# A change to a kernel

A Trainium2 kernel in Tile. Each change is traced through the code before it is run; then its result is given, and at the end why.

## The inputs

The reference program's inputs, by name, type and shape:

~~~text
L0_attn_x: float32 [16, 512, 128]
L0_attn_Wq: float32 [128, 128]
L0_attn_bq: float32 [128]
L0_attn_Wk: float32 [128, 128]
L0_attn_bk: float32 [128]
L0_attn_Wv: float32 [128, 128]
L0_attn_bv: float32 [128]
L0_attn_Wo: float32 [128, 128]
L0_attn_bo: float32 [128]
L0_ffn_gate_w: float32 [8, 128]
L0_ffn_w1: float32 [8, 512, 128]
L0_ffn_w2: float32 [8, 128, 512]
L0_ffn_w3: float32 [8, 512, 128]
~~~

## The kernel

This version passes the check below. Parts that the changes do not touch are left out, as marked.

~~~python
import math
from contextlib import ExitStack
import concourse.bass as bass
import concourse.tile as tile
from concourse import mybir
from concourse._compat import with_exitstack
from concourse.masks import make_identity
F32 = mybir.dt.float32
F32R = mybir.dt.float32r
BF16 = mybir.dt.bfloat16
AF = mybir.ActivationFunctionType
ALU = mybir.AluOpType
AX = mybir.AxisListType
P = 128
NHEADS = 16
DK = 8
NG = 4
HR = 32
NPC = 3
HV = 32
GROUPS = (3, 4, 4, 3, 2)
SPG = max(GROUPS)
BIG = 3.0e38
LEAD = 20
LN_EPS = 1e-5
DEN_MIN = 1e-9
# ... lines 27 to 45 left out
):
    nc = tc.nc
    B, L, D = x.shape
    E, F = w1T.shape[1], w1T.shape[2]
    NT = L // P
    NFC = F // P
    SCALE = 1.0 / math.sqrt(DK)
    assert D == P and L == 512 and NT == 4
    const = ctx.enter_context(tc.tile_pool(name="const", bufs=1))
    work = ctx.enter_context(tc.tile_pool(name="work", bufs=2))
    small = ctx.enter_context(tc.tile_pool(name="small", bufs=2))
    ps = ctx.enter_context(tc.tile_pool(name="ps", bufs=1, space=bass.MemoryType.PSUM))
    group = ctx.enter_context(tc.tile_pool(name="group", bufs=3))
    dram = ctx.enter_context(tc.tile_pool(name="dram", bufs=2, space=bass.MemoryType.DRAM))
    banks = ps.tile([P, 8, 512], F32, name="banks")
    SCORES, MAXIMA, HIDDEN, ELSE, AV = 0, 2, 4, 6, 7
# ... lines 62 to 65 left out
    def age(*ks):
        return min(dealt[0] - freed[k] if k in freed else -1 for k in ks)
    def take(k):
        del freed[k]
        return k
    def release(*ks):
        for k in ks:
            assert k not in freed
            freed[k] = dealt[0]
    def take_pair(home):
        if shared[0] and (home != HIDDEN or AV in freed):
            home = max((SCORES, MAXIMA, HIDDEN), key=lambda k: age(k, k + 1))
        k = home
        return take(k), take(k + 1)
    def pair(ks):
        return banks[:, ks[0] : ks[1] + 1, :]
    def one(dtype=F32):
        def worth(k):
            return age(k, k ^ 1) - 800 if k < ELSE else min(age(k), 800)
        k = max((k for k in sorted(freed) if shared[0] or k >= ELSE), key=worth)
        held.append(take(k))
        bank = banks[:, k, :]
        return bank if dtype == F32 else bank.bitcast(dtype)
    def mm(out, lhsT, rhs, start=True, stop=True):
        nc.tensor.matmul(out, lhsT, rhs, start=start, stop=stop)
        dealt[0] += 2 * rhs.shape[-1]
    class Counted:
        ISSUE = 150
        walked = 0
        def __getattr__(self, name):
            op = getattr(nc.vector, name)
            def counted(*args, **kwargs):
                wide = max(a[:].free_size() for a in args if hasattr(a, "shape"))
                self.walked += wide + self.ISSUE
                return op(*args, **kwargs)
            return counted
    dve = Counted()
    def turned(out, src, identity):
        nc.tensor.transpose(out, src, identity)
        dealt[0] += P
    ident = const.tile([P, P], F32, name="ident")
    make_identity(nc, ident)
    xts = {}
    def load_x(b):
        xt = work.tile([P, NT, D], F32, tag="xt", name=f"xt{b}", bufs=3)
        nc.sync.dma_start(xt, x[b].rearrange("(p t) d -> p t d", t=NT))
        xts[b] = xt
    load_x(0)
    dense = const.tile([P, 4, D], F32, name="dense")
    for i, w in enumerate((wqT, wkT, wvT, woT)):
        nc.sync.dma_start(dense[:, i, :], w)
    gate = const.tile([P, E], F32, name="gate")
    nc.sync.dma_start(gate, gateT)
    bvb = const.tile([P, D], F32, name="bvb")
    nc.sync.dma_start(bvb, bv.partition_broadcast(P))
    bob = const.tile([P, D], F32, name="bob")
    nc.sync.dma_start(bob, bo.partition_broadcast(P))
    bqk = const.tile([P, 2], F32, name="bqk")
    for i, bias in enumerate((bq, bk)):
        nc.sync.dma_start(bqk[:, i : i + 1], bias.rearrange("(d o) -> d o", o=1))
    NOPS = 3
    qts, kts, mts = [], [], []
    for i in range(NOPS):
        qts.append(const.tile([P, 2, L], F32R, name=f"qt{i}"))
        kts.append(const.tile([P, 2, L], F32R, name=f"kt{i}"))
        mts.append(const.tile([P, 2, L], BF16, name=f"mt{i}"))
    ones_b = const.tile([P, P], BF16, name="ones_b")
    nc.gpsimd.memset(ones_b, 1.0)
    ident_b = const.tile([P, P], BF16, name="ident_b")
    dve.tensor_copy(ident_b, ident)
    keymask = const.tile([P, 1], F32, name="keymask")
# ... lines 137 to 139 left out
    for i in range(2):
        va = const.tile([P, NT, NHEADS, HV], F32, name=f"vaug{i}")
        nc.gpsimd.memset(va, 0.0)
        nc.gpsimd.memset(va[:, :, :, 16:18], 2.0)
        dve.tensor_scalar(
            va[:, 0, :, 17:18], va[:, 0, :, 17:18], keymask, None, ALU.mult
        )
        vaugs.append(va)
    revidx = const.tile([P, E], F32, name="revidx")
    for e in range(E):
        dve.memset(revidx[:, e : e + 1], float(E - e))
    mhalf = const.tile([P, NT], F32, name="mhalf")
    dve.memset(mhalf, -0.5)
    WROW = 2 * F + NFC * D
    wcat = dram.tile([E * P, WROW], F32, name="wcat")
    def concat_weights():
        rows = wcat.rearrange("(e p) c -> p e c", p=P)
        nc.sync.dma_start(rows[:, :, 0:F], w1T)
        nc.sync.dma_start(rows[:, :, F : 2 * F], w3T)
        nc.sync.dma_start(rows[:, :, 2 * F : WROW], w2T.rearrange("p e c d -> p e (c d)"))
    def tiles_of(cap):
        return 2 * cap // P + E - 1
    CAP = SPG * L
    JT = CAP // P
    KT = tiles_of(CAP)
    before = const.tile([P, P], F32, name="before")
    nc.gpsimd.memset(before, 1.0)
    nc.gpsimd.affine_select(
        before, before, pattern=[[1, P]], compare_op=ALU.is_gt, fill=0.0, base=0,
        channel_multiplier=-1,
    )
    zeros = const.tile([P, 512], F32, name="zeros")
    nc.gpsimd.memset(zeros, 0.0)
    ones = const.tile([P, P], F32, name="ones")
    nc.gpsimd.memset(ones, 1.0)
    ones8 = const.tile([P, E], F32, name="ones8")
    dve.memset(ones8, 1.0)
    zero8 = const.tile([P, E], F32, name="zero8")
    dve.memset(zero8, 0.0)
    edge = const.tile([P, JT], F32, name="edge")
    for j in range(JT):
        dve.memset(edge[:, j : j + 1], float(j * P))
    kidx = const.tile([P, KT], F32, name="kidx")
    for k in range(KT):
        dve.memset(kidx[:, k : k + 1], float(k))
    pidx_i = const.tile([P, 1], mybir.dt.int32, name="pidx_i")
    nc.gpsimd.iota(pidx_i, pattern=[[0, 1]], base=0, channel_multiplier=1)
    pidx = const.tile([P, 1], F32, name="pidx")
    dve.tensor_copy(pidx, pidx_i)
    def transposed(dst, src_tiles):
        for t, s in enumerate(src_tiles):
            turned(dst[:, t * P : (t + 1) * P], s, ident)
    def layernorm(dst, z, tag):
        st = small.tile([P, NT, 6], F32, tag="lnst", name=f"lnst{tag}")
        mv = small.tile([P, NT, 2], F32, tag="lnmv", name=f"lnmv{tag}")
        for t in range(NT):
            dve.bn_stats(st[:, t, :], z[:, t, :])
            if t % 2 == 1:
                yield None
        for t in range(NT):
            dve.bn_aggr(mv[:, t, :], st[:, t, :])
        rs = small.tile([P, NT], F32, tag="lnrs", name=f"lnrs{tag}")
        dve.tensor_scalar_add(rs, mv[:, :, 1], LN_EPS)
        nc.gpsimd.tensor_tensor(rs, rs, mhalf, ALU.pow)
        yield REST
        yield None
        off = small.tile([P, NT], F32, tag="lnoff", name=f"lnoff{tag}")
        dve.scalar_tensor_tensor(off, mv[:, :, 0], -1.0, rs, ALU.mult, ALU.mult)
        for t in range(NT):
            nc.scalar.activation(
                dst[:, t, :], z[:, t, :], AF.Identity, bias=off[:, t : t + 1],
                scale=rs[:, t : t + 1],
            )
    ONE = "one"
    PAIR = "pair"
    TURN = "turn"
    NOW = "now"
    POOL = "pool"
    REST = "rest"
    SCORE = 680
    qkrows, xTs, vas, xbs, nms, oTs = {}, {}, {}, {}, {}, {}
    def project(b):
        xt = xts[b]
        yield ONE
        pt = one()
        transposed(pt, [xt[:, t, :] for t in range(NT)])
        xT = work.tile([P, L], F32, tag="xT", name=f"xT{b}", bufs=3)
        nc.scalar.copy(xT, pt)
        xTs[b] = xT
        qkrows[b] = [
            dram.tile([NHEADS, HR, L], F32, tag=f"{n}row", name=f"{n}row{b}") for n in "qk"
        ]
        for i, rows in enumerate(qkrows[b]):
            yield ONE
            qk = one()
            mm(qk, dense[:, i, :], xT)
            hi = work.tile([P, L], F32R, tag=f"hi{i}", name=f"hi{i}_{b}", bufs=1)
            nc.scalar.activation(hi, qk, AF.Identity, bias=bqk[:, i : i + 1])
            lo = work.tile([P, L], F32R, tag=f"lo{i}", name=f"lo{i}_{b}", bufs=1)
# ... lines 239 to 243 left out
    def values(b):
        yield ONE
        xt, xT = xts.pop(b), xTs.pop(b)
        xb = work.tile([P, NT, D], F32, tag="xb", name=f"xb{b}", bufs=3)
# ... lines 248 to 265 left out
    def operands(b, half):
        return tuple(o[(2 * b + half) % NOPS] for o in (qts, kts, mts))
    def load_operands(b, half):
        for o, rows in zip(operands(b, half), qkrows[b]):
            nc.sync.dma_start(
                o.bitcast(F32),
                rows[8 * half : 8 * half + 8, :, :].rearrange("(s j) r l -> (j r) s l", j=4),
            )
    def maxima(b, n):
        half, s, t, m = n // 16, n // 8 % 2, n // 2 % 4, 1 - n % 2
        qt, kt, _ = operands(b, half)
        if n % 16 == 0:
            nms[b, half] = small.tile([P, NT, 2, 4], F32, tag="nm", name=f"nm{b}_{half}")
# ... lines 279 to 287 left out
    def reduce_maxima(ks, nm):
        dve.tensor_reduce(nm, pair(ks), AX.X, ALU.max, negate=True)
        release(*ks)
    def put_maxima(b, half):
        yield NOW
        nm = nms.pop((b, half)).rearrange("p t s j -> p t j s")
        pc = small.tile([P, NT, 4, NPC, 2], BF16, tag="pc", name=f"pc{b}_{half}")
        for r in range(NPC):
            dve.tensor_copy(pc[:, :, :, r, :], nm)
            if r < NPC - 1:
                rest = small.tile([P, NT, 4, 2], F32, tag="rest", name=f"rest{b}_{half}_{r}")
# ... lines 299 to 308 left out
        mT = work.tile([n, L], BF16, tag="mT", name=f"mT{b}_{half}", bufs=1)
# ... lines 310 to 321 left out
        for first in (True, False):
# ... lines 323 to 338 left out
    def exponentials(b, n, ks):
        ex = work.tile([P, 2, L], F32, tag="ex", name=f"ex{b}_{n}", bufs=4)
        nc.scalar.activation(ex, pair(ks), AF.Exp, scale=SCALE)
        release(*ks)
        exs[b, n] = ex
    def weighted(b, n):
# ... lines 345 to 352 left out
        if c == NT - 1:
            oT = work.tile([P, L], F32, tag="oT", name=f"oT{b}_{g}", bufs=5)
            nc.scalar.copy(oT, av)
            oTs[b, g] = oT
    def after_attention(b, grp):
        at = work.tile([P, NT, D], F32, tag="at", name=f"at{b}", bufs=1)
        aw = work.tile([P, NT, NHEADS, 18], F32, tag="aw", name=f"aw{b}", bufs=1)
        for t in range(NT):
            yield ONE
            po = one()
            transposed(po, [oTs[b, g][:, t * P : (t + 1) * P] for g in range(NG)])
            nc.scalar.copy(aw[:, t, :, :], po.rearrange("p (h r) -> p h r", r=HV)[:, :, 0:18])
        yield None
        n = NT * NHEADS
        heads = aw.rearrange("p t h r -> p (t h) r")
        dve.scalar_tensor_tensor(
            heads[:, :, 17], heads[:, :, 16], DEN_MIN, heads[:, :, 17], ALU.mult, ALU.max
        )
        den = small.tile([P, n, 2], F32, tag="den", name=f"den{b}")
        dve.reciprocal(den, heads[:, :, 16:18])
        yield None
        both = work.tile([P, n, 2, DK], F32, tag="both", name=f"both{b}", bufs=1)
        dve.tensor_tensor(
            both,
            heads[:, :, 0:16].rearrange("p h (s d) -> p h s d", d=DK),
            den.unsqueeze(3).to_broadcast([P, n, 2, DK]),
            ALU.mult,
        )
        nc.gpsimd.tensor_tensor(
            at.rearrange("p t (h d) -> p (t h) d", d=DK), both[:, :, 0, :], both[:, :, 1, :], ALU.add
        )
        yield None
        yield ONE
        pa = one()
        transposed(pa, [at[:, t, :] for t in range(NT)])
        aT = work.tile([P, L], F32, tag="aT", name=f"aT{b}", bufs=1)
        nc.scalar.copy(aT, pa)
        yield ONE
        pa = one()
        for t in range(NT):
            mm(pa[:, t * D : (t + 1) * D], aT[:, t * P : (t + 1) * P], dense[:, 3, :])
        z = work.tile([P, NT, D], F32, tag="z", name=f"z{b}")
        dve.tensor_tensor(
            z, pa.rearrange("p (t d) -> p t d", d=D), xbs.pop(b), ALU.add
        )
        yield None
        x1 = work.tile([P, NT, D], F32, tag="x1", name=f"x1_{b}")
        yield from layernorm(x1, z, f"a{b}")
        nc.sync.dma_start(grp.x1[b - grp.first], x1.rearrange("p t d -> p (t d)"))
        yield ONE
        px = one()
        transposed(px, [x1[:, t, :] for t in range(NT)])
        x1T = work.tile([P, L], F32, tag="x1T", name=f"x1T{b}", bufs=1)
        nc.scalar.copy(x1T, px)
        yield from route(b, x1, x1T, grp)
        if b == grp.first + grp.size - 1:
            yield None
            yield from plan(grp)
            ready.append(grp)
    class Group:
        def __init__(self, g):
            self.g, self.size, self.first = g, GROUPS[g], sum(GROUPS[:g])
            self.cap = self.size * L
            self.tiles = tiles_of(self.cap)
            self.puts = f"puts{g}"
            self.xg = xgs[g % 2][0 : E * self.cap, :]
            self.yg = dram.tile([KT * P, D], F32, tag="yg", name=f"yg{g}")[0 : self.tiles * P, :]
            self.x1 = dram.tile([SPG, P, NT * D], F32, tag="x1d", name=f"x1d{g}", bufs=3)
            self.wts = group.tile([P, SPG, 2, NT], F32, tag="wts", name=f"wts{g}")
            self.rank = group.tile([P, SPG, 2, NT], F32, tag="rk", name=f"rk{g}")
            self.oh = group.tile([P, SPG, 2 * NT, E], F32, tag="oh", name=f"oh{g}")
            self.count = zero8
            self.last = False
    xgs = []
    for i in range(2):
        xgs.append(dram.tile([E * CAP, D], F32, name=f"xg{i}", bufs=1))
    CLEARS = 8
    def clear(i, part):
        rows = E * CAP // CLEARS
        wide = rows * D // P
        nc.sync.dma_start(
            xgs[i][part * rows : (part + 1) * rows, :]
            .rearrange("(p r) d -> p (r d)", p=P).rearrange("p (n c) -> p n c", c=512),
            zeros.unsqueeze(1).to_broadcast([P, wide // 512, 512]),
        )
    def route(b, x1, x1T, grp):
        i = b - grp.first
        yield ONE
        pg = one()
        for t in range(NT):
            mm(pg[:, t * E : (t + 1) * E], x1T[:, t * P : (t + 1) * P], gate)
        lg = small.tile([P, 2, NT, E], F32, tag="lg", name=f"lg{b}")
        nc.scalar.copy(lg[:, 0, :, :], pg[:, 0 : NT * E].rearrange("p (t e) -> p t e", e=E))
        mx = small.tile([P, 2, NT], F32, tag="mx", name=f"mx{b}")
        oh = grp.oh[:, i, :, :].rearrange("p (s t) e -> p s t e", s=2)
        ix = small.tile([P, 2, NT], F32, tag="ix", name=f"ix{b}")
        wide = [P, NT, E]
        for s in range(2):
            yield None
            if s == 1:
                dve.scalar_tensor_tensor(
                    lg[:, 1, :, :], oh[:, 0, :, :], -BIG, lg[:, 0, :, :], ALU.mult, ALU.add
                )
            dve.tensor_reduce(mx[:, s, :], lg[:, s, :, :], AX.X, ALU.max)
            eq = small.tile(wide, F32, tag="eq", name=f"eq{b}_{s}")
            dve.tensor_tensor(
                eq, lg[:, s, :, :], mx[:, s, :].unsqueeze(2).to_broadcast(wide), ALU.is_equal
            )
            dve.tensor_tensor(eq, eq, revidx.unsqueeze(1).to_broadcast(wide), ALU.mult)
            dve.tensor_reduce(ix[:, s, :], eq, AX.X, ALU.max)
            dve.tensor_tensor(
                oh[:, s, :, :], eq, ix[:, s, :].unsqueeze(2).to_broadcast(wide), ALU.is_equal
            )
        yield None
        ab = small.tile(wide, F32, tag="ab", name=f"ab{b}")
        dve.scalar_tensor_tensor(
            ab, lg[:, 0, :, :], -1.0, lg[:, 0, :, :], ALU.mult, ALU.max
        )
        fac = small.tile([P, 2, NT, E], F32, tag="fac", name=f"fac{b}")
        for s in range(2):
            dve.tensor_tensor(
                fac[:, s, :, :], ab, mx[:, s, :].unsqueeze(2).to_broadcast(wide), ALU.max
            )
        yield None
        dif = small.tile([P, 2 * NT, E], F32, tag="dif", name=f"dif{b}")
        dve.tensor_tensor(
            dif,
            mx.rearrange("p s t -> p (s t)").unsqueeze(2).to_broadcast([P, 2 * NT, E]),
            lg.rearrange("p s t e -> p (s t) e"),
            ALU.subtract,
        )
        keep = small.tile([P, 2 * NT, E], F32, tag="keep", name=f"keep{b}")
        dve.scalar_tensor_tensor(
            keep, fac.rearrange("p s t e -> p (s t) e"), JITTER2, dif, ALU.mult, ALU.is_ge
        )
        ez = small.tile([P, 2 * NT, E], F32, tag="ez", name=f"ez{b}")
# ... lines 489 to 491 left out
        sm = small.tile([P, 2 * NT], F32, tag="sm", name=f"sm{b}")
# ... lines 493 to 501 left out
        sel = small.tile(wide, F32, tag="sel", name=f"sel{b}")
# ... lines 503 to 509 left out
        pre = small.tile([P, 2, NT, E], F32, tag="pre", name=f"pre{b}")
        nc.scalar.copy(pre, pk[:, 0 : 2 * n].rearrange("p (s t e) -> p s t e", s=2, e=E))
        yield None
        rank = small.tile([P, NT + 1, E], F32, tag="rank", name=f"rank{b}")
        dve.tensor_copy(rank[:, 0, :], grp.count)
        for t in range(NT):
            dve.tensor_tensor(
                rank[:, t + 1, :], rank[:, t, :], pre[:, 1, t, :], ALU.add
            )
        grp.count = rank[:, NT, :]
        full = small.tile(wide, F32, tag="full", name=f"full{b}")
        dve.tensor_tensor(
            full, rank[:, 0:NT, :], pre[:, 0, :, :], ALU.add
        )
        yield None
        own = small.tile([P, 2, NT, E], F32, tag="own", name=f"own{b}")
        for s in range(2):
            dve.tensor_tensor(own[:, s, :, :], oh[:, s, :, :], full, ALU.mult)
        dve.tensor_reduce(grp.rank[:, i, :, :], own, AX.X, ALU.add)
        slot = small.tile([P, 2, NT], F32, tag="slot", name=f"slot{b}")
        dve.tensor_scalar(
            slot, ix, -float(grp.cap), float(E * grp.cap), ALU.mult, ALU.add
        )
        sloti = small.tile([P, 2, NT], mybir.dt.int32, tag="sloti", name=f"sloti{b}")
        dve.tensor_tensor(sloti, slot, grp.rank[:, i, :, :], ALU.add)
        for t in range(NT):
            for s in range(2):
                yield POOL
                put = nc.gpsimd.indirect_dma_start(
                    out=grp.xg, out_offset=bass.IndirectOffsetOnAxis(ap=sloti[:, s, t : t + 1], axis=0),
                    in_=x1[:, t, :], in_offset=None,
                    bounds_check=E * grp.cap - 1, oob_is_err=True,
                )
                tc.declare_no_dep(put.ins, group=grp.puts, reason="rows of different tokens")
                tc.add_to_no_dep_group(grp.puts, put.ins)
    def plan(grp):
        g, I32 = grp.g, mybir.dt.int32
        JT, KT = grp.cap // P, grp.tiles
        full = small.tile([P, E, JT], F32, tag="pl_full", name=f"pl_full{g}")
        dve.tensor_tensor(
            full, grp.count.unsqueeze(2).to_broadcast([P, E, JT]),
            edge[:, 0:JT].unsqueeze(1).to_broadcast([P, E, JT]), ALU.is_gt,
        )
        num = small.tile([P, E], F32, tag="pl_num", name=f"pl_num{g}")
        dve.tensor_reduce(num, full, AX.X, ALU.add)
        end = small.tile([P, E], F32, tag="pl_end", name=f"pl_end{g}")
        dve.tensor_tensor_scan(end, ones8, num, 0.0, ALU.mult, ALU.add)
        yield None
        past = small.tile([P, KT, E], F32, tag="pl_past", name=f"pl_past{g}")
        wide = [P, KT, E]
        dve.tensor_tensor(
            past, kidx[:, 0:KT].unsqueeze(2).to_broadcast(wide), end.unsqueeze(1).to_broadcast(wide), ALU.is_ge
        )
        ek = small.tile([P, KT], F32, tag="pl_ek", name=f"pl_ek{g}")
        dve.tensor_reduce(ek, past, AX.X, ALU.add)
        dve.tensor_tensor(past, past, num.unsqueeze(1).to_broadcast(wide), ALU.mult)
        jk = small.tile([P, KT], F32, tag="pl_jk", name=f"pl_jk{g}")
        dve.tensor_reduce(jk, past, AX.X, ALU.add)
        dve.tensor_tensor(jk, kidx[:, 0:KT], jk, ALU.subtract)
        yield None
        dve.tensor_scalar_min(ek, ek, float(E - 1))
        dve.tensor_scalar_min(jk, jk, float(JT - 1))
        grp.rows = group.tile([P, 2 * KT], I32, tag="rows", name=f"rows{g}")
        rows = grp.rows.rearrange("p (k s) -> p k s", s=2)
        dve.tensor_scalar_mul(rows[:, :, 0], ek, float(P))
        dve.tensor_scalar_mul(jk, jk, float(P))
        dve.scalar_tensor_tensor(rows[:, :, 1], ek, float(grp.cap), jk, ALU.mult, ALU.add)
        first = small.tile([P, E], F32, tag="pl_first", name=f"pl_first{g}")
        dve.tensor_tensor(first, end, num, ALU.subtract)
        dve.tensor_scalar_mul(first, first, float(P))
        n = grp.size * 2 * NT
        yield None
        base = small.tile([P, n, E], F32, tag="pl_base", name=f"pl_base{g}")
        dve.tensor_tensor(
            base, grp.oh[:, 0 : grp.size, :, :].rearrange("p i q e -> p (i q) e"),
            first.unsqueeze(1).to_broadcast([P, n, E]), ALU.mult,
        )
        back = small.tile([P, n], F32, tag="pl_back", name=f"pl_back{g}")
        dve.tensor_reduce(back, base, AX.X, ALU.add)
        grp.yrow = group.tile([P, SPG, 2, NT], I32, tag="yrow", name=f"yrow{g}")
        dve.tensor_tensor(
            grp.yrow[:, 0 : grp.size, :, :].rearrange("p i s t -> p (i s t)"), back,
            grp.rank[:, 0 : grp.size, :, :].rearrange("p i s t -> p (i s t)"), ALU.add,
        )
    FETCHES = 4
    def fetch(grp, k):
        g = grp.g
        ws = work.tile([P, WROW], F32, tag="ws", name=f"ws{g}_{k}", bufs=6)
        if k % FETCHES == 0:
            why = "plan() clamps both"
            n = min(2 * FETCHES, 2 * (grp.tiles - k))
            _, at = nc.values_load_multi_w_load_instructions(
                grp.rows[0:1, 2 * k : 2 * k + n], engines=[mybir.EngineType.SP], min_val=0,
                max_val=E * CAP, skip_runtime_bounds_check_because=why,
            )
            grp.at = [
                nc.s_assert_within(
                    r, 0, (E * grp.cap - P) if i % 2 else (E - 1) * P,
                    skip_runtime_bounds_check_because=why,
                )
                for i, r in enumerate(at)
            ]
        wat, xat = grp.at[k % FETCHES * 2 : k % FETCHES * 2 + 2]
        nc.sync.dma_start(ws, wcat[bass.ds(wat, P), :])
        xs = work.tile([P, D], F32, tag="xs", name=f"xs{g}_{k}", bufs=3)
        nc.sync.dma_start(xs, grp.xg[bass.ds(xat, P), :])
        return ws, xs
    def experts(grp):
        g, KT = grp.g, grp.tiles
        got, xsTs, hTs = {}, {}, {}
        def up(k, s, ks):
            for c in range(NFC):
                if c == NFC // 2:
                    yield None
                f = s * F + c * P
                mm(banks[:, ks[s], c * P : (c + 1) * P], got[k][0][:, f : f + P], xsTs[k])
        def activate(k, ks):
            th = work.tile([P, 512], F32, tag="th", name=f"th{g}_{k}", bufs=2)
            nc.scalar.activation(th, banks[:, ks[0], :], AF.Tanh, scale=0.5)
            hT = work.tile([P, 512], F32, tag="hT", name=f"hT{g}_{k}", bufs=3)
            def before():
                dve.scalar_tensor_tensor(th, th, 1.0, banks[:, ks[0], :], ALU.add, ALU.mult)
                release(ks[0])
            def beside():
                dve.tensor_tensor(hT, th, banks[:, ks[1], :], ALU.mult)
                release(ks[1])
                hTs[k] = hT
            late.append(before)
            return beside
        def down_and_turn(j, k):
            pt = one()
            yx = work.tile([P, 2, D], F32, tag="yx", name=f"yx{g}_{k}", bufs=4)
            lo, hi = 0 if j >= 0 else 1, 2 if k < KT else 1
            if k < KT:
                turned(pt[:, D : 2 * D], got[k][1], ident)
                xsTs[k] = yx[:, 1, :]
            if j >= 0:
                while j not in hTs:
                    late.pop(0)()
                ws, hT = got.pop(j)[0], hTs.pop(j)
                for c in range(NFC):
                    mm(
                        pt[:, 0:D], hT[:, c * P : (c + 1) * P],
                        ws[:, 2 * F + c * D : 2 * F + (c + 1) * D],
                        start=(c == 0), stop=(c == NFC - 1),
                    )
            nc.scalar.copy(
                yx[:, lo:hi, :], pt[:, lo * D : hi * D].rearrange("p (s d) -> p s d", d=D)
            )
            if j >= 0:
                nc.sync.dma_start(grp.yg[j * P : (j + 1) * P, :], yx[:, 0, :])
        for k in range(AHEAD):
            got[k] = fetch(grp, k)
        for _ in range(WAIT):
            yield TURN
        yield ONE
        down_and_turn(-1, 0)
        for k in range(KT + 2):
            grp.last = k >= KT - 1
            if k < KT:
                yield PAIR
                ks = take_pair(HIDDEN)
                yield from up(k, 0, ks)
                beside = activate(k, ks)
            if k > 1 or k + 1 < KT:
                yield ONE
                down_and_turn(k - 2, k + 1)
            if k < KT:
                yield None
                yield from up(k, 1, ks)
                late.append(beside)
                if k + AHEAD < KT:
                    got[k + AHEAD] = fetch(grp, k + AHEAD)
    def finish(grp, i):
        b = grp.first + i
        yt = work.tile([P, 2, NT, D], F32, tag="yt", name=f"yt{b}", bufs=1)
        for t in range(NT):
            for s in range(2):
                yield POOL
                nc.gpsimd.indirect_dma_start(
                    out=yt[:, s, t, :], out_offset=None, in_=grp.yg,
                    in_offset=bass.IndirectOffsetOnAxis(ap=grp.yrow[:, i, s, t : t + 1], axis=0),
                    bounds_check=grp.tiles * P - 1, oob_is_err=True,
                )
        for _ in range(spare[0]):
            yield REST
        xr = work.tile([P, NT, D], F32, tag="xr", name=f"xr{b}", bufs=1)
        nc.sync.dma_start(xr.rearrange("p t d -> p (t d)"), grp.x1[i])
        z = work.tile([P, NT, D], F32, tag="z", name=f"z2_{b}")
        for t in range(NT):
            w = grp.wts[:, i, :, t : t + 1]
            dve.scalar_tensor_tensor(
                z[:, t, :], yt[:, 0, t, :], w[:, 0, :], xr[:, t, :], ALU.mult, ALU.add
            )
            dve.scalar_tensor_tensor(
                z[:, t, :], yt[:, 1, t, :], w[:, 1, :], z[:, t, :], ALU.mult, ALU.add
            )
            if t % 2 == 1:
                yield None
        y = work.tile([P, NT, D], F32, tag="y", name=f"y{b}", bufs=1)
        yield from layernorm(y, z, f"f{b}")
        nc.sync.dma_start(out[b].rearrange("(p t) d -> p t d", t=NT), y)
    ready, finishing, late = [], [], []
    spare = [3]
    UNITS = 32
    FULL = 2400
    EASE = 2300
    PATIENCE = 3
    WAIT = 8
    AHEAD = 3
    CHAIN = 32
    BASE = 1450
    TILE = 12 * 2 * P + P
    grps, active, begun, finals, running = {}, [], {}, [], []
    class Steps:
        def __init__(self, gen):
            self.gen, self.last = gen, None
            self.more()
        def of(self, grp):
            self.grp, self.left = grp, grp.tiles * TILE
            after = grp.first + grp.size + (GROUPS[grp.g + 1] if grp.g + 1 < len(GROUPS) else 0)
            self.until = UNITS * after + CHAIN + WAIT - 2
            return self
        def more(self):
            self.need = next(self.gen, "end")
            while held:
                release(held.pop())
            return self.need != "end"
    def start(turn, gen):
        begun.setdefault(turn, []).append(gen)
    def call(f, *args):
        yield None
        f(*args)
    for b in range(B):
        at = UNITS * b
        if b > 0:
            start(at - UNITS + 5, call(load_operands, b, 0))
# ... lines 747 to 758 left out
    def everything():
        for gen in (project(0),):
# ... lines 761 to 765 left out
        turn, last_final, carry, served = -LEAD, -UNITS, 0, dve.walked
        end = UNITS * B
        while turn < end + 2 or active or running or finishing or ready or late:
# ... lines 769 to 778 left out
            if ahead:
                pm = maxima(*divmod(turn + LEAD, UNITS))
            if now:
                exponentials(b, n, next(unit))
            if ahead:
                reduce_maxima(*pm)
                if (turn + LEAD) % 16 == 15:
                    gen = put_maxima((turn + LEAD) // UNITS, (turn + LEAD) % UNITS // 16)
                    active.insert(0, Steps(gen))
            while late:
                late.pop(0)()
            active.extend(Steps(gen) for gen in begun.pop(turn, []))
            if n == 2 and 0 < b <= B:
                g = next(g for g in range(len(GROUPS)) if b <= sum(GROUPS[: g + 1]))
                if g not in grps:
                    grps[g] = Group(g)
                active.append(Steps(after_attention(b - 1, grps[g])))
            if finishing and (turn - last_final >= UNITS - 16 or turn >= end):
                if not any(gen in active for gen in finals):
                    finals.append(Steps(finishing.pop(0)))
                    active.append(finals[-1])
                    last_final = turn
            if ready and all(gen.grp.last for gen in running) and len(running) < 2:
                grp = ready.pop(0)
                running.append(Steps(experts(grp)).of(grp))
            gen = next((gen for gen in active if gen.need == ONE), None)
            order = [gen] if gen else []
            order += [gen for gen in active if gen.need != ONE]
            put = None
            for gen in order:
                if gen.need == POOL and put:
                    continue
                if gen.last is None:
                    gen.last = turn
                if gen.need in (ONE, NOW, POOL, REST) or dve.walked - served < FULL or turn >= end or turn - gen.last > PATIENCE:
                    gen.last, put = turn, put or gen.need == POOL
                    if not gen.more():
                        active.remove(gen)
            if n % 2 == 1 and 1 < turn <= end + 1:
                weighted(*divmod(turn - 3, UNITS))
            for gen in running:
                if gen.need == TURN:
                    gen.more()
            if running:
                gen = running[0]
                goal = gen.left / max(gen.until - turn, 1)
                if turn >= end and gen.grp.g == len(GROUPS) - 1:
                    goal = TILE // 2
                    spare[0] = 6 if finishing else 0
                elif turn < end:
                    goal += BASE
                carry += goal
            else:
                carry = 0
            while running and dealt[0] - before_turn < carry:
                gen, at = running[0], dealt[0]
                if gen.need == TURN:
# ... lines 836 to 849 left out
def kernel(**inputs):
# ... lines 851 to 853 left out
    def lay(a, *perm):
        a = np.asarray(a)
        return np.ascontiguousarray(a.transpose(perm) if perm else a)
    g = {k: np.asarray(v) for k, v in inputs.items()}
    E, F, D = g["L0_ffn_w1"].shape
# ... lines 859 to 871 left out
    for name, a in laid.items():
        arrays[f"in_{name}"] = a
        args.append(
            nc.dram_tensor(f"in_{name}", a.shape, mybir.dt.from_np(a.dtype), kind="ExternalInput").ap()
        )
    args.append(nc.dram_tensor("out_0", laid["x"].shape, F32, kind="ExternalOutput").ap())
# ... lines 878 to 882 left out
~~~

## The check

Each version is built for the chip and then run in the instruction-level simulator with its race detector on. The run must end, and the outputs must be finite and agree with the reference within bounds. A version can fail by a data race, a semaphore race, a deadlock, NaN or inf, wrong values, a read of memory that it has not written, or a refusal by the build. The simulator fills memory that was never written with NaN and refuses most reads of bytes that still belong to an earlier tile. Tile gives a tile its slot at its first write; tiles of one tag take their slots in the order in which the code first writes them, while other ready work may be reordered; a deadlock over slots is found when the kernel is built. The race detector takes semaphore waits and drains, with what follows from them, as order. Queue order serves between TensorE's matmuls and transposes, except in the row-tile case below; on another engine it does not order a compute instruction's write after an earlier compute instruction's read, whatever the distance. It also counts as data races, when nothing orders them, two engines on one PSUM bank and 32-partition quadrant, reads included; two matmuls from different row tiles of one tiling mode into one bank and quadrant; and two Pool instructions in which different Q7 cores both read or both write the same 16 partitions, the cores being counted from each operand's start partition. A wait on an engine's compute instruction covers its earlier compute instructions. Most reads of SBUF or PSUM bytes last written under another tensor's name are refused, padding included.

## Change 1, to the kernel above

~~~diff
--- before.py
+++ after.py
@@ -162,13 +162,14 @@
     CAP = SPG * L
     JT = CAP // P
     KT = tiles_of(CAP)
+    ZW = 520
     before = const.tile([P, P], F32, name="before")
     nc.gpsimd.memset(before, 1.0)
     nc.gpsimd.affine_select(
         before, before, pattern=[[1, P]], compare_op=ALU.is_gt, fill=0.0, base=0,
         channel_multiplier=-1,
     )
-    zeros = const.tile([P, 512], F32, name="zeros")
+    zeros = const.tile([P, ZW], F32, name="zeros")
     nc.gpsimd.memset(zeros, 0.0)
     ones = const.tile([P, P], F32, name="ones")
     nc.gpsimd.memset(ones, 1.0)
@@ -189,6 +190,17 @@
     def transposed(dst, src_tiles):
         for t, s in enumerate(src_tiles):
             turned(dst[:, t * P : (t + 1) * P], s, ident)
+    XW = D + 2
+    YROWS = SPG * NT * P * 2
+    token = const.tile([P, SPG, NT], F32, name="token")
+    dve.tensor_scalar_mul(token[:, 0, 0:1], pidx, float(2 * NT))
+    for t in range(1, NT):
+        dve.tensor_scalar_add(token[:, 0, t : t + 1], token[:, 0, 0:1], float(2 * t))
+    for i in range(1, SPG):
+        dve.tensor_scalar_add(token[:, i, :], token[:, 0, :], float(i * P * NT * 2))
+    nobody = const.tile([P, 2], F32, name="nobody")
+    dve.tensor_scalar_add(nobody[:, 0:1], pidx, float(YROWS))
+    dve.tensor_scalar_mul(nobody[:, 1:2], nobody[:, 0:1], -1.0)
     def layernorm(dst, z, tag):
         st = small.tile([P, NT, 6], F32, tag="lnst", name=f"lnst{tag}")
         mv = small.tile([P, NT, 2], F32, tag="lnmv", name=f"lnmv{tag}")
@@ -207,14 +219,14 @@
         dve.scalar_tensor_tensor(off, mv[:, :, 0], -1.0, rs, ALU.mult, ALU.mult)
         for t in range(NT):
             nc.scalar.activation(
-                dst[:, t, :], z[:, t, :], AF.Identity, bias=off[:, t : t + 1],
+                dst[:, t, 0:D], z[:, t, :], AF.Identity, bias=off[:, t : t + 1],
                 scale=rs[:, t : t + 1],
             )
     ONE = "one"
     PAIR = "pair"
     TURN = "turn"
+    POOL = "pool"
     NOW = "now"
-    POOL = "pool"
     REST = "rest"
     SCORE = 680
     qkrows, xTs, vas, xbs, nms, oTs = {}, {}, {}, {}, {}, {}
@@ -396,12 +408,15 @@
             z, pa.rearrange("p (t d) -> p t d", d=D), xbs.pop(b), ALU.add
         )
         yield None
-        x1 = work.tile([P, NT, D], F32, tag="x1", name=f"x1_{b}")
+        x1 = work.tile([P, NT, XW], F32, tag="x1", name=f"x1_{b}")
+        nc.gpsimd.tensor_copy(x1[:, :, D], token[:, b - grp.first, :])
         yield from layernorm(x1, z, f"a{b}")
-        nc.sync.dma_start(grp.x1[b - grp.first], x1.rearrange("p t d -> p (t d)"))
+        nc.sync.dma_start(
+            grp.x1[b - grp.first].rearrange("p (t d) -> p t d", d=D), x1[:, :, 0:D]
+        )
         yield ONE
         px = one()
-        transposed(px, [x1[:, t, :] for t in range(NT)])
+        transposed(px, [x1[:, t, 0:D] for t in range(NT)])
         x1T = work.tile([P, L], F32, tag="x1T", name=f"x1T{b}", bufs=1)
         nc.scalar.copy(x1T, px)
         yield from route(b, x1, x1T, grp)
@@ -415,25 +430,24 @@
             self.cap = self.size * L
             self.tiles = tiles_of(self.cap)
             self.puts = f"puts{g}"
+            self.gets = f"gets{g}"
             self.xg = xgs[g % 2][0 : E * self.cap, :]
-            self.yg = dram.tile([KT * P, D], F32, tag="yg", name=f"yg{g}")[0 : self.tiles * P, :]
+            self.yd = dram.tile([YROWS + P, D], F32, tag="yd", name=f"yd{g}")
             self.x1 = dram.tile([SPG, P, NT * D], F32, tag="x1d", name=f"x1d{g}", bufs=3)
             self.wts = group.tile([P, SPG, 2, NT], F32, tag="wts", name=f"wts{g}")
-            self.rank = group.tile([P, SPG, 2, NT], F32, tag="rk", name=f"rk{g}")
-            self.oh = group.tile([P, SPG, 2 * NT, E], F32, tag="oh", name=f"oh{g}")
             self.count = zero8
             self.last = False
     xgs = []
     for i in range(2):
-        xgs.append(dram.tile([E * CAP, D], F32, name=f"xg{i}", bufs=1))
+        xgs.append(dram.tile([E * CAP, XW], F32, name=f"xg{i}", bufs=1))
     CLEARS = 8
     def clear(i, part):
         rows = E * CAP // CLEARS
-        wide = rows * D // P
+        wide = rows * XW // P
         nc.sync.dma_start(
             xgs[i][part * rows : (part + 1) * rows, :]
-            .rearrange("(p r) d -> p (r d)", p=P).rearrange("p (n c) -> p n c", c=512),
-            zeros.unsqueeze(1).to_broadcast([P, wide // 512, 512]),
+            .rearrange("(p r) d -> p (r d)", p=P).rearrange("p (n c) -> p n c", c=ZW),
+            zeros.unsqueeze(1).to_broadcast([P, wide // ZW, ZW]),
         )
     def route(b, x1, x1T, grp):
         i = b - grp.first
@@ -444,7 +458,7 @@
         lg = small.tile([P, 2, NT, E], F32, tag="lg", name=f"lg{b}")
         nc.scalar.copy(lg[:, 0, :, :], pg[:, 0 : NT * E].rearrange("p (t e) -> p t e", e=E))
         mx = small.tile([P, 2, NT], F32, tag="mx", name=f"mx{b}")
-        oh = grp.oh[:, i, :, :].rearrange("p (s t) e -> p s t e", s=2)
+        oh = small.tile([P, 2, NT, E], F32, tag="oh", name=f"oh{b}")
         ix = small.tile([P, 2, NT], F32, tag="ix", name=f"ix{b}")
         wide = [P, NT, E]
         for s in range(2):
@@ -464,6 +478,7 @@
                 oh[:, s, :, :], eq, ix[:, s, :].unsqueeze(2).to_broadcast(wide), ALU.is_equal
             )
         yield None
+        nc.gpsimd.tensor_copy(x1[:, :, D + 1], ix[:, 0, :])
         ab = small.tile(wide, F32, tag="ab", name=f"ab{b}")
         dve.scalar_tensor_tensor(
             ab, lg[:, 0, :, :], -1.0, lg[:, 0, :, :], ALU.mult, ALU.max
@@ -525,13 +540,14 @@
         own = small.tile([P, 2, NT, E], F32, tag="own", name=f"own{b}")
         for s in range(2):
             dve.tensor_tensor(own[:, s, :, :], oh[:, s, :, :], full, ALU.mult)
-        dve.tensor_reduce(grp.rank[:, i, :, :], own, AX.X, ALU.add)
+        rk = small.tile([P, 2, NT], F32, tag="rk", name=f"rk{b}")
+        dve.tensor_reduce(rk, own, AX.X, ALU.add)
         slot = small.tile([P, 2, NT], F32, tag="slot", name=f"slot{b}")
         dve.tensor_scalar(
             slot, ix, -float(grp.cap), float(E * grp.cap), ALU.mult, ALU.add
         )
         sloti = small.tile([P, 2, NT], mybir.dt.int32, tag="sloti", name=f"sloti{b}")
-        dve.tensor_tensor(sloti, slot, grp.rank[:, i, :, :], ALU.add)
+        dve.tensor_tensor(sloti, slot, rk, ALU.add)
         for t in range(NT):
             for s in range(2):
                 yield POOL
@@ -562,34 +578,34 @@
         )
         ek = small.tile([P, KT], F32, tag="pl_ek", name=f"pl_ek{g}")
         dve.tensor_reduce(ek, past, AX.X, ALU.add)
+        step = small.tile([P, E], F32, tag="pl_step", name=f"pl_step{g}")
+        dve.tensor_scalar_mul(step, grp.count, -1.0)
+        dve.tensor_tensor(step[:, 0 : E - 1], step[:, 0 : E - 1], grp.count[:, 1:E], ALU.add)
+        steps = small.tile([P, KT, E], F32, tag="pl_steps", name=f"pl_steps{g}", bufs=1)
+        dve.tensor_tensor(steps, past, step.unsqueeze(1).to_broadcast(wide), ALU.mult)
+        own = small.tile([P, KT], F32, tag="pl_own", name=f"pl_own{g}")
+        dve.tensor_reduce(own, steps, AX.X, ALU.add)
+        yield None
         dve.tensor_tensor(past, past, num.unsqueeze(1).to_broadcast(wide), ALU.mult)
         jk = small.tile([P, KT], F32, tag="pl_jk", name=f"pl_jk{g}")
         dve.tensor_reduce(jk, past, AX.X, ALU.add)
         dve.tensor_tensor(jk, kidx[:, 0:KT], jk, ALU.subtract)
-        yield None
         dve.tensor_scalar_min(ek, ek, float(E - 1))
         dve.tensor_scalar_min(jk, jk, float(JT - 1))
+        yield None
         grp.rows = group.tile([P, 2 * KT], I32, tag="rows", name=f"rows{g}")
         rows = grp.rows.rearrange("p (k s) -> p k s", s=2)
         dve.tensor_scalar_mul(rows[:, :, 0], ek, float(P))
         dve.tensor_scalar_mul(jk, jk, float(P))
         dve.scalar_tensor_tensor(rows[:, :, 1], ek, float(grp.cap), jk, ALU.mult, ALU.add)
-        first = small.tile([P, E], F32, tag="pl_first", name=f"pl_first{g}")
-        dve.tensor_tensor(first, end, num, ALU.subtract)
-        dve.tensor_scalar_mul(first, first, float(P))
-        n = grp.size * 2 * NT
-        yield None
-        base = small.tile([P, n, E], F32, tag="pl_base", name=f"pl_base{g}")
-        dve.tensor_tensor(
-            base, grp.oh[:, 0 : grp.size, :, :].rearrange("p i q e -> p (i q) e"),
-            first.unsqueeze(1).to_broadcast([P, n, E]), ALU.mult,
-        )
-        back = small.tile([P, n], F32, tag="pl_back", name=f"pl_back{g}")
-        dve.tensor_reduce(back, base, AX.X, ALU.add)
-        grp.yrow = group.tile([P, SPG, 2, NT], I32, tag="yrow", name=f"yrow{g}")
-        dve.tensor_tensor(
-            grp.yrow[:, 0 : grp.size, :, :].rearrange("p i s t -> p (i s t)"), back,
-            grp.rank[:, 0 : grp.size, :, :].rearrange("p i s t -> p (i s t)"), ALU.add,
+        dve.tensor_scalar_add(jk, jk, pidx)
+        grp.mark = group.tile([P, 3, KT], F32, tag="mark", name=f"mark{g}")
+        dve.tensor_scalar(grp.mark[:, 0, :], ek, -1.0, float(E), ALU.mult, ALU.add)
+        dve.scalar_tensor_tensor(
+            grp.mark[:, 1, :], own, grp.count[:, 0:1], jk, ALU.add, ALU.is_gt
+        )
+        dve.tensor_scalar(
+            grp.mark[:, 2, :], grp.mark[:, 1, :], nobody[:, 1:2], nobody[:, 0:1], ALU.mult, ALU.add
         )
     FETCHES = 4
     def fetch(grp, k):
@@ -611,12 +627,12 @@
             ]
         wat, xat = grp.at[k % FETCHES * 2 : k % FETCHES * 2 + 2]
         nc.sync.dma_start(ws, wcat[bass.ds(wat, P), :])
-        xs = work.tile([P, D], F32, tag="xs", name=f"xs{g}_{k}", bufs=3)
+        xs = work.tile([P, XW], F32, tag="xs", name=f"xs{g}_{k}", bufs=3)
         nc.sync.dma_start(xs, grp.xg[bass.ds(xat, P), :])
         return ws, xs
     def experts(grp):
         g, KT = grp.g, grp.tiles
-        got, xsTs, hTs = {}, {}, {}
+        got, xsTs, hTs, tos = {}, {}, {}, {}
         def up(k, s, ks):
             for c in range(NFC):
                 if c == NFC // 2:
@@ -641,8 +657,19 @@
             yx = work.tile([P, 2, D], F32, tag="yx", name=f"yx{g}_{k}", bufs=4)
             lo, hi = 0 if j >= 0 else 1, 2 if k < KT else 1
             if k < KT:
-                turned(pt[:, D : 2 * D], got[k][1], ident)
+                xs = got[k][1]
+                turned(pt[:, D : 2 * D], xs[:, 0:D], ident)
                 xsTs[k] = yx[:, 1, :]
+                to = small.tile([P, 1], F32, tag="to", name=f"to{g}_{k}", bufs=4)
+                mark = grp.mark[:, :, k : k + 1]
+                nc.gpsimd.tensor_scalar(
+                    to, xs[:, D + 1 : D + 2], mark[:, 0, :], xs[:, D : D + 1],
+                    ALU.is_equal, ALU.add,
+                )
+                tos[k] = small.tile([P, 1], mybir.dt.int32, tag="toi", name=f"toi{g}_{k}", bufs=4)
+                nc.gpsimd.tensor_scalar(
+                    tos[k], to, mark[:, 1, :], mark[:, 2, :], ALU.mult, ALU.add
+                )
             if j >= 0:
                 while j not in hTs:
                     late.pop(0)()
@@ -657,7 +684,13 @@
                 yx[:, lo:hi, :], pt[:, lo * D : hi * D].rearrange("p (s d) -> p s d", d=D)
             )
             if j >= 0:
-                nc.sync.dma_start(grp.yg[j * P : (j + 1) * P, :], yx[:, 0, :])
+                get = nc.gpsimd.indirect_dma_start(
+                    out=grp.yd, out_offset=bass.IndirectOffsetOnAxis(ap=tos.pop(j), axis=0),
+                    in_=yx[:, 0, :], in_offset=None,
+                    bounds_check=YROWS + P - 1, oob_is_err=True,
+                )
+                tc.declare_no_dep(get.ins, group=grp.gets, reason="rows of different slots")
+                tc.add_to_no_dep_group(grp.gets, get.ins)
         for k in range(AHEAD):
             got[k] = fetch(grp, k)
         for _ in range(WAIT):
@@ -682,27 +715,24 @@
                     got[k + AHEAD] = fetch(grp, k + AHEAD)
     def finish(grp, i):
         b = grp.first + i
-        yt = work.tile([P, 2, NT, D], F32, tag="yt", name=f"yt{b}", bufs=1)
-        for t in range(NT):
-            for s in range(2):
-                yield POOL
-                nc.gpsimd.indirect_dma_start(
-                    out=yt[:, s, t, :], out_offset=None, in_=grp.yg,
-                    in_offset=bass.IndirectOffsetOnAxis(ap=grp.yrow[:, i, s, t : t + 1], axis=0),
-                    bounds_check=grp.tiles * P - 1, oob_is_err=True,
-                )
+        n = P * NT * 2
+        yt = work.tile([P, NT, 2, D], F32, tag="yt", name=f"yt{b}", bufs=1)
+        nc.sync.dma_start(
+            yt, grp.yd[i * n : (i + 1) * n, :].rearrange("(p t s) d -> p t s d", t=NT, s=2)
+        )
+        xr = work.tile([P, NT, D], F32, tag="xr", name=f"xr{b}", bufs=1)
+        nc.sync.dma_start(xr.rearrange("p t d -> p (t d)"), grp.x1[i])
         for _ in range(spare[0]):
             yield REST
-        xr = work.tile([P, NT, D], F32, tag="xr", name=f"xr{b}", bufs=1)
-        nc.sync.dma_start(xr.rearrange("p t d -> p (t d)"), grp.x1[i])
+        yield None
         z = work.tile([P, NT, D], F32, tag="z", name=f"z2_{b}")
         for t in range(NT):
             w = grp.wts[:, i, :, t : t + 1]
             dve.scalar_tensor_tensor(
-                z[:, t, :], yt[:, 0, t, :], w[:, 0, :], xr[:, t, :], ALU.mult, ALU.add
+                z[:, t, :], yt[:, t, 1, :], w[:, 0, :], xr[:, t, :], ALU.mult, ALU.add
             )
             dve.scalar_tensor_tensor(
-                z[:, t, :], yt[:, 1, t, :], w[:, 1, :], z[:, t, :], ALU.mult, ALU.add
+                z[:, t, :], yt[:, t, 0, :], w[:, 1, :], z[:, t, :], ALU.mult, ALU.add
             )
             if t % 2 == 1:
                 yield None
@@ -722,8 +752,8 @@
     TILE = 12 * 2 * P + P
     grps, active, begun, finals, running = {}, [], {}, [], []
     class Steps:
-        def __init__(self, gen):
-            self.gen, self.last = gen, None
+        def __init__(self, gen, urgent=False):
+            self.gen, self.urgent, self.last = gen, urgent, None
             self.more()
         def of(self, grp):
             self.grp, self.left = grp, grp.tiles * TILE
@@ -792,8 +822,8 @@
                 g = next(g for g in range(len(GROUPS)) if b <= sum(GROUPS[: g + 1]))
                 if g not in grps:
                     grps[g] = Group(g)
-                active.append(Steps(after_attention(b - 1, grps[g])))
-            if finishing and (turn - last_final >= UNITS - 16 or turn >= end):
+                active.append(Steps(after_attention(b - 1, grps[g]), urgent=b == sum(GROUPS[: g + 1])))
+            if finishing and (turn - last_final >= UNITS - 10 or turn >= end):
                 if not any(gen in active for gen in finals):
                     finals.append(Steps(finishing.pop(0)))
                     active.append(finals[-1])
@@ -804,14 +834,17 @@
             gen = next((gen for gen in active if gen.need == ONE), None)
             order = [gen] if gen else []
             order += [gen for gen in active if gen.need != ONE]
-            put = None
+            put = False
             for gen in order:
                 if gen.need == POOL and put:
                     continue
                 if gen.last is None:
                     gen.last = turn
-                if gen.need in (ONE, NOW, POOL, REST) or dve.walked - served < FULL or turn >= end or turn - gen.last > PATIENCE:
-                    gen.last, put = turn, put or gen.need == POOL
+                free = dve.walked - served < FULL or turn >= end
+                late_by = turn - gen.last - (1 if gen.urgent else PATIENCE)
+                if gen.need in (ONE, NOW, POOL, REST) or free or late_by > 0:
+                    put = put or gen.need == POOL
+                    gen.last = turn
                     if not gen.more():
                         active.remove(gen)
             if n % 2 == 1 and 1 < turn <= end + 1:
~~~

### Trace

1. The hunks, in order.
- `ZW = 520`; `zeros` becomes [128, 520].
- New: `XW = 130`, `YROWS = 4096`, constants `token` [128,4,4] and `nobody` [128,2].
- `layernorm` writes `dst[:, t, 0:D]`; `POOL` moves up a line.
- `x1` becomes [128,4,130]; Pool copies `token` into column 128; its store and transposes read `0:D`.
- `Group`: `yg`, `rank`, `oh` go; DRAM tag `yd` [4224,128] and no-dep group `gets` arrive; `xg` rows and `clear` widen.
- `route`: `oh`, `rk` move to `small`; Pool copies `ix[:, 0, :]` into column 129.
- `plan`: `step`, `steps`, `own`, `grp.mark` replace `yrow`.
- `fetch`: `xs` is [128,130].
- `down_and_turn`: two Pool `tensor_scalar`s (tags `to`, `toi`, 4 slots); an indirect scatter into `yd` replaces the plain store.
- `finish`: one plain load of `yt` [128,4,2,128]; `xr` loads earlier.
- Scheduling: `urgent`, `UNITS - 10`.

2. `clear`, with E = 8 (an input shape; `ones8` and `zero8` carry it): rows = 8·2048/8 = 2048, wide = 2048·130/128 = 2080 = 4·520. The rearrange divides, and all 130 columns of `xg` get zeros. The calls of `clear` are left out.

3. Is every column of `x1` written before `in_=x1[:, t, :]`? Columns 0..127 come from `layernorm`, 128 from the `token` copy, 129 from the `ix` copy, which stands after the `s` loop and before the puts. All 130 are written under the name `x1_b`. Both Pool copies are SBUF fp32 starting at partition 0, so each core keeps its own 16 partitions.

4. Row numbers. `token[p, i, t] = 1024·i + 8p + 2t`. `finish` reads `(p t s)` from `i·1024`, so row 1024i + 8p + 2t + s matches. `mark[:, 0]` = E − ek, and `ix` = E − e through `revidx`, so `is_equal` gives 1 when the tile's expert is the token's first choice. That result lands at s = 1, and `finish` pairs `yt[:, t, 1, :]` with `w[:, 0, :]`. The second choice lands at s = 0 with `w[:, 1, :]`. The largest row is 3072 + 1016 + 6 + 1 = 4095, below `YROWS`.

5. Valid rows. `step[e] = count[e+1] − count[e]` for e < 7, `step[7] = −count[7]`. `steps` is formed before `past` is multiplied by `num`. The sum telescopes: `own + count[0] = count[ek]`, and 0 when all eight entries of `past` are 1. `mark[:, 1]` = (that count > 128·jk + p). Example: count 390, num 4; tile jk = 3 covers ranks 384..511, so p = 0..5 are valid. `mark[:, 2]` is 0 for valid rows and 4096 + p otherwise. Stale `xg` rows are finite, so `to·0` is 0. The lines that form `pre` are left out.

6. Does `finish` read unwritten `yd` bytes? Each token has two slots, each valid in exactly one tile, so rows 0..1024·size − 1 are all written under `yd{g}`. Rows 4096..4223 are never read.

7. Slots of `toi`. Calls run (−1,0), (−2,1), (−1,2), (0,3), (1,4). In (0,3) `tos[3]` is written with 0, 1, 2 live: four slots, which `bufs=4` supplies, and `tos.pop(0)` follows. In (1,4) the slot of `tos[0]` returns once scatter 0 is complete, and scatter 0 is already issued. The last calls, up to (KT−1, KT+2), only pop. When `grp.last` is set three are live, leaving one for the next group's (−1,0). The rest of the `running` loop is left out.

8. Slots of `wts` with finals 22 turns apart. Group 1 has `until` = 32·11 + 38 = 390, so its finals start near 390, 412, 434, 456. `wts4` is written after turn 482. This comes after the reads that free the slot, if the experts keep to `until`. `grp.count` is read two yields later than before; `rank` has two slots and the following route is a batch away.

9. Operands of the two Pool `tensor_scalar`s: SBUF only, fp32 pointer scalars, partition 0, values up to 4223 exact in fp32. Whether GpSimd takes `is_equal` or an int32 output there, the Trainium skill does not say. That stays a possibility of refusal, not a finding. SBUF use falls overall: `oh`, `rk` and `yrow` leave the three-slot `group` pool.

10. Indices inside one scatter. The Trainium skill, "DMA: Bandwidth & Descriptors", requires unique destination indices within one DMA. Valid rows differ by token and choice, and spare rows are 4096 + p. This holds.

11. Do two scatters write the same row? Group 0: cap 1536, tiles = 24 + 7 = 31. The used tiles number Σ ceil(count/128), between 24 and 31. Every tile past the used ones has `mark[:, 1]` = 0 and writes all of rows 4096..4223. The last used tile writes 4096 + p for its empty partitions. With, say, 28 used tiles, scatters 28, 29 and 30 each write the same 128 rows, and scatter 27 shares some. Only when all 31 tiles are used is there no such tail, and that would need to hold in all five groups. So the reason `"rows of different slots"` is false for the spare rows.

12. What orders scatter j+1 after scatter j? `tc.declare_no_dep(get.ins, group=grp.gets, ...)` removes the write-after-write edge on `yd`. The inputs of j+1 are `tos[j+1]`, written before scatter j was issued, and the `yx` filled by the next `nc.scalar.copy`. That `yx` slot waits for the readers of the tile four back, scatter j−3 among them. The `toi` write ahead of scatter j+1 on Pool also waits only for scatter j−3. Neither covers j. The same skill page states that two DMAs through one queue are not ordered and that only the completion semaphore orders them. The old store wrote disjoint blocks `yg[j*P:(j+1)*P]`, and the puts write rows `e·cap + rank`, each once per group; the new scatters are the first overlapping writes without a wait. Scatters j and j+1 write the same DRAM bytes unordered.

13. Weighing. Shapes, indices, slot counts and reads close in steps 2 to 8, and the output values would be right, since the spare rows are never read. A refusal of the Pool operands would come earlier but no printed line shows one. The overlap of steps 11 and 12 follows from printed lines, does not depend on the schedule, and arises by the tail of a group's experts, most likely already in group 0. What remains open is whether the detector honours the no-dep declaration; off TensorE, the check names only waits and drains, with what follows from them, as order. The forecast is a data race on rows 4096..4223 of `yd`.

Verdict before the run: it fails with a data race (chance of passing: 30 in 100).

### Result

The version failed with a data race.

~~~text
RaceCondition: Single-core race (core 0)
WRITE(yd0_838) without proper synchronization with prior op WRITE(yd0_838) that updates DMASW4_49 to 176, but this WRITE only waited on DMASW4_49 >= 160. Both are SDMA packets (numbered per (queue, engine) ring, over the whole run, in the order their producers registered them): prior is packet #84 on SWDGE queue 0 (qPoolDynamic) engine 0; current is packet #85 on SWDGE queue 0 (qPoolDynamic) engine 0: same ring (engine 0), but no packet from #84 up to (not including) #85 carries DMB or WB, and a bit on the later packet itself orders nothing before it. Remedy: DMB or WB on the earlier packet (o [cut]
Prior Instruction I-6090 :  PL DMACopy wait:S[Activation_49]>=489 out=[dt.float32@yd0_838_set:[[128, 4224], [1, 128]]] in=[dt.float32@yx0_31_6082_set:[[256, 128], [1, 128]], dt.int32@toi0_28_5767_set:[[1, 128], [1, 1]], R[Pool_val_4223_6088]] queue=qPoolDynamic mode=Copy oob_is_err=True cce_op=AluOpType.bypass single_packet=False ant_dge_precooked=False  update:S[DMASW4_49]+=16
Current Instruction I-6143 :  PL DMACopy wait:S[Pool_49]>=121 out=[dt.float32@yd0_838_set:[[128, 4224], [1, 128]]] in=[dt.float32@yx0_32_6135_set:[[256, 128], [1, 128]], dt.int32@toi0_29_5887_set:[[1, 128], [1, 1]], R[Pool_val_4223_6141]] queue=qPoolDynamic mode=Copy oob_is_err=True cce_op=AluOpType.bypass single_packet=False ant_dge_precooked=False  update:S[DMASW5_49]+=16
~~~

## Trying a fix

Steps 11 and 12 found this. `yx0_31` with `toi0_28` is scatter 28, prior; `yx0_32` with `toi0_29` is scatter 29, which waited only for `DMASW4_49` at 160, not 176. Packets #84 and #85 share engine 0; the remedy is cut. Spare rows need separate addresses per tile.

~~~diff
--- before.py
+++ after.py
@@ -199,7 +199,8 @@
     for i in range(1, SPG):
         dve.tensor_scalar_add(token[:, i, :], token[:, 0, :], float(i * P * NT * 2))
-    nobody = const.tile([P, 2], F32, name="nobody")
-    dve.tensor_scalar_add(nobody[:, 0:1], pidx, float(YROWS))
-    dve.tensor_scalar_mul(nobody[:, 1:2], nobody[:, 0:1], -1.0)
+    YALL = YROWS + KT * P
+    nobody = const.tile([P, KT], F32, name="nobody")
+    dve.tensor_scalar(nobody, kidx, float(P), float(YROWS), ALU.mult, ALU.add)
+    dve.tensor_scalar_add(nobody, nobody, pidx)
     def layernorm(dst, z, tag):
         st = small.tile([P, NT, 6], F32, tag="lnst", name=f"lnst{tag}")
@@ -433,5 +434,5 @@
             self.gets = f"gets{g}"
             self.xg = xgs[g % 2][0 : E * self.cap, :]
-            self.yd = dram.tile([YROWS + P, D], F32, tag="yd", name=f"yd{g}")
+            self.yd = dram.tile([YALL, D], F32, tag="yd", name=f"yd{g}")
             self.x1 = dram.tile([SPG, P, NT * D], F32, tag="x1d", name=f"x1d{g}", bufs=3)
             self.wts = group.tile([P, SPG, 2, NT], F32, tag="wts", name=f"wts{g}")
@@ -605,6 +606,6 @@
             grp.mark[:, 1, :], own, grp.count[:, 0:1], jk, ALU.add, ALU.is_gt
         )
-        dve.tensor_scalar(
-            grp.mark[:, 2, :], grp.mark[:, 1, :], nobody[:, 1:2], nobody[:, 0:1], ALU.mult, ALU.add
+        dve.scalar_tensor_tensor(
+            grp.mark[:, 2, :], grp.mark[:, 1, :], 0.0, nobody[:, 0:KT], ALU.is_equal, ALU.mult
         )
     FETCHES = 4
@@ -688,5 +689,5 @@
                     out=grp.yd, out_offset=bass.IndirectOffsetOnAxis(ap=tos.pop(j), axis=0),
                     in_=yx[:, 0, :], in_offset=None,
-                    bounds_check=YROWS + P - 1, oob_is_err=True,
+                    bounds_check=YALL - 1, oob_is_err=True,
                 )
                 tc.declare_no_dep(get.ins, group=grp.gets, reason="rows of different slots")
~~~

Tile k sends its empty partitions to 4096 + 128·k + p, so no two scatters of a group share a row and the declaration becomes true. The largest index is 4096 + 39·128 − 1 = 9087, exact in fp32. `nobody` grows to 39 columns and `yd` to 9088 rows. The remaining risks are a refusal of `is_equal` as the first operation, and a race in later groups that the first message hid. Both look small. Chance of passing: 83 in 100.

The patched version passed the check.

The pass confirms that with separate spare rows no pair of scatters in any group is reported; it was not run on a chip. The patch cures the overlap and adds no wait: the scatters keep the order that the slots of their tiles give, and the last ones of a group stay unordered among themselves. It gives up only space: `yd` grows from 4224 to 9088 rows and `nobody` from 2 to 39 columns.

## Why change 1 failed

The message gives the deciding rule, and the Trainium skill, "DMA: Bandwidth & Descriptors", agrees: a later descriptor may finish writing before an earlier one, and the completion semaphore orders two DMAs. Before the change the `yg` stores wrote disjoint blocks. The puts are under a declaration of the same kind, with the group `grp.puts`, and a distinct `sloti` row per token and choice keeps it true. `finish` reads no spare row, so by the code only the checker objects.

The trace in hindsight. The verdict before the run was right. Steps 11 and 12 decided it: shared spare rows, and the wait removed by `declare_no_dep`. Step 11 is loose in "Only when all 31 tiles are used is there no such tail, and that would need to hold in all five groups": 31 is the count of groups 0 and 3, the others have 39, 39 and 23, and with every tile used each expert's partly filled tile still writes spare rows. Step 12 is false in "The `toi` write ahead of scatter j+1 on Pool also waits only for scatter j−3": the calls are (j, j+3), so the write of `tos[j+4]` ahead of scatter j+1 takes the slot of `tos[j]` and waits for scatter j, as step 7 says for (1,4). "Neither covers j" holds in group 0 only from call (28,31) on, where `k < KT` fails and no `toi` is written, which fits the reported pair. Step 8 is false in "`grp.count` is read two yields later than before": its last read in `plan` stood before the first yield and now stands after the third, so it is three yields later. The result settles that the detector does not take the declaration as order, and that the build takes the Pool `is_equal` and int32 output. The pass of the patched version bears out the shapes, slots and values of steps 2 to 8, of which 2, 5, 7 and 8 rested on left-out lines.

To carry over. When indirect scatters into one DRAM tensor are put in a no-dep group, list the destination rows of every scatter, including the rows that empty partitions are dumped to, and check that no two scatters share one unless something else orders them.
